# A change to a kernel

A Trainium2 kernel in raw Bass. Each change is traced through the code before it is run; then its result is given, and at the end why.

## The inputs

From the reference program:

~~~python
kernel_name = 'mk_decoder_preln_d1_seqx_r8_5b6403'
~~~

The reference program's inputs, by name, type and shape:

~~~text
x: float32 [32, 128, 128]
ctx_1024: float32 [32, 77, 128]
L0_attn_Wq: float32 [128, 128]
L0_attn_bq: float32 [128]
L0_attn_Wk: float32 [128, 128]
L0_attn_bk: float32 [128]
L0_attn_Wv: float32 [128, 128]
L0_attn_bv: float32 [128]
L0_attn_Wp: float32 [128, 128]
L0_attn_bp: float32 [128]
L0_xattn_Wq: float32 [128, 128]
L0_xattn_bq: float32 [128]
L0_xattn_Wk: float32 [128, 128]
L0_xattn_bk: float32 [128]
L0_xattn_Wv: float32 [128, 128]
L0_xattn_bv: float32 [128]
L0_xattn_Wo: float32 [128, 128]
L0_xattn_bo: float32 [128]
L0_ffn_Wg: float32 [128, 8]
L0_ffn_bg: float32 [8]
L0_ffn_W1: float32 [8, 128, 512]
L0_ffn_b1: float32 [8, 512]
L0_ffn_W2: float32 [8, 512, 128]
L0_ffn_b2: float32 [8, 128]
L0_ffn_gamma: float32 [128]
L0_ffn_beta: float32 [128]
~~~

## The kernel

This version passes the check below. Parts that the changes do not touch are left out, as marked.

~~~python
import concourse.bass as bass
from concourse import mybir
from contextlib import ExitStack
F32 = mybir.dt.float32
F16 = mybir.dt.float16
BF16 = mybir.dt.bfloat16
I32 = mybir.dt.int32
U32 = mybir.dt.uint32
ALU = mybir.AluOpType
ACT = mybir.ActivationFunctionType
AX = mybir.AxisListType
P = 128
SEQS, L, D, LC = 32, 128, 128, 77
H, HD = 16, 8
GS = 4
NG = SEQS // GS
TOK = GS * L
CTOK = GS * LC
NJ, NB = 4, 4
VW = 32
VG = 16
SCALE = 1.0 / 8.0 ** 0.5
EPS = 1e-5
E, HID = 8, 512
NTOK = SEQS * L
TOPK = 2
HC = HID // P
REGION = NTOK + P
ROUND = 8
NT = -(-((NTOK * TOPK) // P + E - 1) // ROUND) * ROUND
# ... lines 31 to 51 stand in the diff
        self.seq = slot - LAG if cross else slot
        self.group, self.i = self.seq // GS, self.seq % GS
        self.keys = LC if cross else L
def steps_of():
    out = []
    for slot in range(SLOTS):
# ... lines 58 to 62 left out
STEPS = steps_of()
NS = len(STEPS)
SELF_STEP = {st.seq: st.at for st in STEPS if not st.cross}
CROSS_STEP = {st.seq: st.at for st in STEPS if st.cross}
def parts_of(st):
    if not st.cross and st.slot < LAG:
        return (0, 1)
    if st.cross and st.slot >= SEQS:
        return (0, 1)
# ... lines 72 to 81 stand in the diff
            if part == 0 and st.cross:
                at = 0
            if at == j and 0 <= g < NG:
                out.append((name, g))
    return out
def places(st, slot, part):
    return st.slot // GS if st.slot % GS == slot and part in parts_of(st) else None
ALL_ITEMS = FIRST_ITEMS + [it for st in STEPS for j in range(NJ) for it in items_at(st, j)]
TAIL_ITEMS = [(name, g) for g in range(NG) for name in ("x3t", "log", "pos") if (name, g) not in ALL_ITEMS]
# ... lines 91 to 94 left out
def decoder_layer(nc, x, ctx_t, w_self, b_self, bp, w_cross, b_cross, bo, wg, bg, w1, b1, w2, b2,
# ... lines 96 to 98 left out
    with stack:
        def sb(name, shape, dt=F32):
            return stack.enter_context(nc.sbuf_tensor(name, shape, dt))
        def pb(name, shape, dt=F32):
            return stack.enter_context(nc.psum_tensor(name, shape, dt))
        def sem(name):
            return stack.enter_context(nc.semaphore(name))
        x_rows = x.rearrange("(g i) l d -> l g i d", i=GS)
        out_rows = out.rearrange("s l d -> l s d")
        routed = nc.dram_tensor("routed", (SPARE + P, PAYW), F32, kind="Internal").ap()
        expert_out = nc.dram_tensor("expert_out", (YROWS + P, D), F32, kind="Internal").ap()
        def parts_in_dram(name, width):
# ... lines 111 to 118 stand in the diff
        bcross = sb("bcross", [P, 3])
        bqk = sb("bqk", [P, 5])
        bqk2 = sb("bqk2", [P, 3])
        cosb = sb("cosb", [P, L])
        sinb = sb("sinb", [P, L])
        onesr = sb("onesr", [P, NB, P], BF16)
        idf = sb("idf", [P, P])
# ... lines 126 to 136 stand in the diff
        ebaser, iota8 = etab[:, 0, :], etab[:, 1, :]
# ... lines 138 to 145 stand in the diff
        rs1 = sb("rs1", [P, GS])
        ve1 = sb("ve1", [P, GS])
        xn1 = sb("xn1", [P, GS, D])
        xc = sb("xc", [P, 2, GS, D])
        xnt = sb("xnt", [P, TOK])
# ... lines 151 to 159 left out
        X1S = 2
        x1 = sb("x1", [P, X1S, D])
        x1c = sb("x1c", [P, RING, D])
        st2 = sb("st2", [P, 2, 6])
# ... lines 164 to 181 stand in the diff
        lg = sb("lg", [P, GS, E])
        top = sb("top", [P, GS, 8])
# ... lines 184 to 194 left out
        slot = sb("slot", [P, GS, E])
# ... lines 196 to 232 left out
        S = [pb(f"S{i}", [P, 512]) for i in range(2)]
        ST = [pb(f"ST{i}", [P, 512]) for i in range(2)]
        AV = pb("AV", [P, 512])
# ... lines 236 to 246 stand in the diff
        s_cb = sem("s_cb")
# ... lines 248 to 255 stand in the diff
        s_ot = sem("s_ot")
        s_w = [sem(f"s_w{i}") for i in range(2)]
        s_wf = [sem(f"s_wf{i}") for i in range(2)]
        s_bvb = sem("s_bvb")
        s_cbp = sem("s_cbp")
        s_raw1 = sem("s_raw1")
# ... lines 262 to 275 left out
        s_x1 = sem("s_x1")
# ... lines 277 to 287 left out
        s_x1c = sem("s_x1c")
        s_none = sem("s_none")
        s_hot = sem("s_hot")
        s_scat = sem("s_scat")
# ... lines 292 to 304 stand in the diff
            eng.compute_val(value)
# ... lines 306 to 343 left out
        s_fin = sem("s_fin")
# ... lines 345 to 358 stand in the diff
        ) + tuple((bqk2[32 * b:32 * b + 32, :], by_row(b_cross, 3, b)) for b in range(NB)) + tuple(
            (onesr[32 * j:32 * j + 32, :, :], ones_rows[32 * j:32 * j + 32, j, :, :]) for j in range(NJ))
        SET_STEPS = 7
# ... lines 362 to 370 stand in the diff
            sp.dma_start(edges[:, :], tile_edge).then_inc(s_edges, 16)
            def weights(e):
                at = slice(e * HID, (e + 1) * HID)
                sp.dma_start(w1s[:, at], w1[e, :, :]).then_inc(s_wts, 16)
# ... lines 375 to 382 stand in the diff
                sp.dma_start(ctxb[:, :], ctx_t[:, g * CTOK:(g + 1) * CTOK]).then_inc(s_ctx, 16)
            def park(name, dram, parts, g):
                sp.wait_ge(s_rep[name], 16 * 4 * g)
                sp.dma_start(dram.rearrange("h p n -> p h n"), parts).then_inc(s_park[name], 16)
            def spread(name, dram, rows, g, first):
                sp.wait_ge(s_park[name], 16 * (g + 1))
# ... lines 389 to 391 left out
            def rows_q(g):
                sp.wait_ge(s_parts, 2 * g + 1)
                park("q", q_parts, rpart[:, 0, :, :], g)
                spread("q", q_parts, qs[:, g % 2, :, :], g, True)
            def rows_k(g):
                sp.wait_ge(s_parts, 2 * g + 2)
                park("k", k_parts, rpart[:, 1, :, :], g)
                spread("k", k_parts, ks[:, g % 2, :, :], g, False)
            def rows_q2(g):
                sp.wait_ge(s_q2lo, g + 1)
                park("q2", q2_parts, q2part[:, :, :], g)
                spread("q2", q2_parts, q2s[:, g % 2, :, :], g, True)
            def rows_k2(g):
                sp.wait_ge(s_k2lo, g + 1)
                park("k2", k2_parts, k2part[:, :, :], g)
                spread("k2", k2_parts, k2s[:, g % 2, :, :], g, False)
            def keep(g):
                sp.wait_ge(s_xn2, CROSS_STEP[g * GS + GS - 1] + 1)
# ... lines 410 to 432 stand in the diff
            for e in range(E):
                c = sp.value_load(countsi[0:1, e:e + 1], min_val=0, max_val=NTOK)
                sp.dma_start(routed[bass.ds(c + e * REGION, P), :], filler[:, :]).then_inc(s_fill, 16)
            sp.wait_ge(s_fill, 16 * (E + 1))
            sp.wait_ge(s_scat, scat_count(NG - 1))
            sp.wait_ge(s_tab, 1)
# ... lines 439 to 462 left out
        def _(pe):
# ... lines 464 to 484 left out
            def scores(st, p):
                scores_ready(st, p)
                for b in range(NB):
# ... lines 488 to 494 stand in the diff
                if beside:
                    scores_ready(beside, j)
                rows = slice(32 * j, 32 * j + 32)
# ... lines 498 to 504 stand in the diff
                last.then_inc(s_st, 1)
            def values(st, m):
                if m == 0 and st.at:
                    pe.wait_ge(s_ot, st.at)
                pe.wait_ge(s_exp, NJ * st.at + 2 * m + 2)
                v = va2 if st.cross else va
                for second in range(2):
                    for pair in range(2):
                        for j in (2 * m, 2 * m + 1):
                            b, c = 2 * pair + second, 2 * (j % 2) + pair
                            at = VW * (st.i * H + NB * j + b) + VG * (1 - second)
# ... lines 516 to 538 stand in the diff
                if c > 1:
                    pe.wait_ge(s_wf[bank], c - 1)
                if name == "xnt":
                    pe.wait_ge(s_xn1, g * GS + GS)
                    for i in range(GS):
                        last = tr(w[:, i * L:(i + 1) * L], xn1[:, i, :], idf[:, :])
                elif name in ("q", "rq", "k", "rk"):
                    fb, fc = item("xnt", g)
                    pe.wait_ge(s_wf[fb], fc)
                    if g == 0:
                        pe.wait_ge(s_perm, 4)
# ... lines 550 to 556 stand in the diff
                        pe.wait_ge(s_perm, 6)
# ... lines 558 to 569 stand in the diff
                    last = mm(w[:, :], wqk2[:, 0, :], x2t[:, :], start=True, stop=True)
                elif name == "x3t":
                    pe.wait_ge(s_xn2, CROSS_STEP[g * GS + GS - 1] + 1)
                    for i in range(GS):
                        last = tr(w[:, i * L:(i + 1) * L], pay[:, g % 2, i, 0, 0:D], idf[:, :])
                elif name == "log":
                    fb, fc = item("x3t", g)
                    pe.wait_ge(s_wf[fb], fc)
                    for i in range(GS):
                        last = mm(w[:, i * E:(i + 1) * E], xn3t[:, i * L:(i + 1) * L], wgs[:, :], start=True, stop=True)
                else:
# ... lines 581 to 584 left out
                    for i in range(1, GS):
                        mm(w[:, i * E:GS * E], onesb[:, :], hb[:, 0:GS - i, :].rearrange("p i e -> p (i e)"),
                           start=False, stop=False)
                    for i in range(GS):
                        last = mm(w[:, i * E:(i + 1) * E], onesb[:, :], seenb[:, :], start=False, stop=(i == GS - 1))
# ... lines 590 to 626 stand in the diff
            mm(S[0][:, 0:E], onesb[:, :], seenb[:, :], start=True, stop=False)
            for i in range(GS):
                last = mm(S[0][:, 0:E], onesb[:, :], hotb[:, i, :], start=False, stop=(i == GS - 1))
            last.then_inc(s_cnt, 1)
# ... lines 631 to 670 left out
            for n in range(CHUNKS):
                for k in range(TOPK):
                    pe.wait_ge(s_y2[k][n % 4], 16 * (n // 4 + 1))
                    last = mm(SUM[n % 4][:, :], idf[:, :], y2[n % 4][:, k, :], start=False, stop=(k == TOPK - 1))
                last.then_inc(s_add, 1)
# ... lines 676 to 678 left out
        def _(act):
            act.wait_ge(s_ready, 1)
            act.activation(gexp[:, :], half[:, :], ACT.Copy)
            def move(dst, src, s, **kw):
# ... lines 683 to 700 stand in the diff
                    act.wait_ge(s_park["q" if k == 0 else "k"], 16 * g)
                act.activation(rpart[:, k, 0, :], ra[:, k, :], ACT.Copy).then_inc(s_rhi, 1)
            def work(name, g):
                bank, c = item(name, g)
# ... lines 705 to 722 left out
                elif name == "q2":
                    if g:
                        act.wait_ge(s_park["q2"], 16 * g)
                    act.activation(q2part[:, 0, :], w[:, :], ACT.Identity, bias=bqk2[:, 0:1]).then_inc(s_q2hi, 1)
                elif name == "x3t":
                    move(xn3t[:, :], w[:, :], s_wf[bank])
                    act.activation(pay[:, g % 2, :, 1, 0:D], pay[:, g % 2, :, 0, 0:D], ACT.Copy).then_inc(s_copy, 1)
# ... lines 730 to 756 stand in the diff
                work(name, g)
                if name in ("rq", "rk"):
                    high_part(0, ("rq", "rk").index(name))
# ... lines 760 to 771 stand in the diff
                    gate(g)
            act.activation(onormt[:, 0:GS], half[:, :], ACT.Gelu)
            act.wait_ge(s_tab, 1)
            def turn(m, c, has):
                if has(1):
# ... lines 777 to 781 left out
                    for q in range(HC):
                        last = act.activation(ht[:, k, q, :], S[k][:, q * P:(q + 1) * P], ACT.Gelu,
# ... lines 784 to 793 left out
        def _(dve):
            V = nc.vector
            dve.wait_ge(s_ready, 1)
            def bias_rows():
                dve.wait_ge(s_const, 16 * len(CONSTS))
# ... lines 799 to 833 stand in the diff
                else:
                    dve.wait_ge(s_xfree, st.group + 1)
# ... lines 836 to 845 stand in the diff
                dve.wait_ge(s_raw2, n + 1)
                V.bn_aggr(mv2[:, n % 2, :], st2[:, n % 2, :]).then_inc(s_x1, 1)
            def work(name, g):
                bank, c = item(name, g)
# ... lines 850 to 892 left out
            def mark(g):
                n = 2 * GS
                dve.wait_ge(s_route, g * CHOOSE + n)
                routed_step(g, n + 1, V.tensor_copy(topf[:, :, :], topi[:, :, 0:TOPK]))
                routed_step(g, n + 2, V.tensor_tensor(
                    hot[:, :, :, :], iota8.unsqueeze(1).unsqueeze(1).to_broadcast([P, GS, TOPK, E]),
                    topf[:, :, :].unsqueeze(3).to_broadcast([P, GS, TOPK, E]), ALU.is_equal))
                V.tensor_tensor(hotb[:, :, :], hot[:, :, 0, :], hot[:, :, 1, :], ALU.add).then_inc(s_hot, 1)
                V.tensor_tensor(gap[:, :], top[:, :, 1], top[:, :, 0], ALU.subtract).then_inc(s_gap, 1)
# ... lines 902 to 906 left out
            def place_last():
# ... lines 908 to 913 left out
                bank, c = item("pos", NG - 1)
                dve.wait_ge(s_wf[bank], c)
# ... lines 916 to 918 left out
                dve.wait_ge(s_scat, scat_count(NG - 2))
                V.tensor_copy(dest[:, :, :], destf[:, :, :])
                dve.wait_ge(s_gexp, NG)
# ... lines 922 to 943 stand in the diff
            normed_group(0)
# ... lines 945 to 956 stand in the diff
            for name, g in TAIL_ITEMS:
                if name == "pos":
                    mark(g)
# ... lines 960 to 1048 left out
        def _(pool):
# ... lines 1050 to 1061 left out
            def set_up_later():
# ... lines 1063 to 1066 left out
                G.memset(pay[:, :, :, :, :], 0.0).then_inc(s_none, 1)
                pool.wait_ge(s_none, 4)
                G.tensor_copy(seenb[:, :], seen[:, :]).then_inc(s_seen, 1)
            def norm_group(g):
                pool.wait_ge(s_st1, g * GS + GS)
                G.tensor_scalar(ve1[:, :], mv1[:, :, 1], EPS, None, ALU.add).then_inc(s_nrm1, 1)
                pool.wait_ge(s_nrm1, g * 2 + 1)
# ... lines 1074 to 1080 stand in the diff
                    bank, c = item(name, g)
                    pool.wait_ge(s_wf[bank], c)
                G.tensor_tensor(ra[:, k, :], ra[:, k, :], rb[:, k, :], ALU.add).then_inc(s_sum, 1)
            def low_part(g, k):
                pool.wait_ge(s_rhi, 2 * g + k + 1)
                G.tensor_tensor(rpart[:, k, 1, :], ra[:, k, :], rpart[:, k, 0, :], ALU.subtract).then_inc(s_parts, 1)
            def norm_instance(st):
                n = st.at
                mean, var = mv2[:, n % 2, 0:1], mv2[:, n % 2, 1:2]
                pool.wait_ge(s_x1, n + 1)
                G.tensor_scalar(ve2[:, :], var, EPS, None, ALU.add).then_inc(s_nrm2, 1)
                pool.wait_ge(s_nrm2, 2 * n + 1)
# ... lines 1093 to 1102 stand in the diff
                        if g == 0:
                            pool.wait_ge(s_none, 4)
                        if g >= 2:
                            pool.wait_ge(s_scat, scat_count(g - 2))
                            pool.wait_ge(s_keep[g % 2], 16 * (g // 2))
                    G.tensor_scalar(pay[:, st.group % 2, st.i, 0, 0:D], x2all[:, st.seq * D:(st.seq + 1) * D], mean, rs2[:, :],
                                    ALU.subtract, ALU.mult).then_inc(s_xn2, 1)
            PLACE = 10
            def place_tokens(g):
# ... lines 1112 to 1137 left out
                G.tensor_copy(dest[:, :, :], destf[:, :, :]).then_inc(s_pay, 1)
                assert n == PLACE
            def scatter(g, some):
                pool.wait_ge(s_pay, g + 1)
                for i in some:
                    for k in range(TOPK):
# ... lines 1144 to 1179 stand in the diff
            pool.wait_ge(s_x1, NS)
            for k in range(2):
                pool.wait_ge(s_keep[k], 16 * NG // 2)
            pool.wait_ge(s_fill, 16 * (E + 1))
            for n in range(CHUNKS):
                r = x2all[:, n * FC * D:(n + 1) * FC * D].rearrange("p (s d) -> p s d", d=D)
                G.tensor_tensor(r, r, betar[:, :].unsqueeze(1).to_broadcast([P, FC, D]), ALU.add).then_inc(s_xb, 1)
# ... lines 1187 to 1213 left out
          "row_id", "tile_edge", "fill")
# ... lines 1215 to 1249 left out
    rows = np.zeros((P, NJ, NB, P), bf16)
# ... lines 1251 to 1275 left out
~~~

## The check

Each version is built for the chip and then run in the instruction-level simulator with its race detector on. The run must end, and the outputs must be finite and agree with the reference within bounds. A version can fail by a data race, a semaphore race, a deadlock, NaN or inf, wrong values, a read of memory that it has not written, or a refusal by the build. The simulator fills memory that was never written with NaN and refuses most reads of bytes that still belong to an earlier tile. The race detector takes semaphore waits and drains, with what follows from them, as order. Queue order serves between TensorE's matmuls and transposes, except in the row-tile case below; on another engine it does not order a compute instruction's write after an earlier compute instruction's read, whatever the distance. It also counts as data races, when nothing orders them, two engines on one PSUM bank and 32-partition quadrant, reads included; two matmuls from different row tiles of one tiling mode into one bank and quadrant; and two Pool instructions in which different Q7 cores both read or both write the same 16 partitions, the cores being counted from each operand's start partition. A wait on an engine's compute instruction covers its earlier compute instructions. Most reads of SBUF or PSUM bytes last written under another tensor's name are refused, padding included.

## Change 1, to the kernel above

~~~diff
--- before.py
+++ after.py
@@ -31,21 +31,19 @@
 PAYW = D + 2
 SPARE = E * REGION
 YROWS = TOPK * NTOK
-LAG = 6
-CTXS = 2
+LAG = 10
+AHEAD = 2
+RING = 12
 PERIOD = {
-    (0, 0): [(1, "k2", -1)],
-    (0, 1): [(1, "v2", -1), (3, "x2t", -1)],
-    (1, 0): [(0, "q2", -1), (2, "xnt", 1)],
-    (1, 1): [(2, "q", 1), (2, "rq", 1), (2, "k", 1), (2, "rk", 1)],
-    (2, 0): [],
-    (2, 1): [(1, "v", 1), (3, "x3t", -2)],
-    (3, 0): [(2, "log", -2)],
-    (3, 1): [(1, "pos", -2)],
+    (0, 0): [(0, "q", 1), (1, "rq", 1), (2, "k", 1), (3, "rk", 1)],
+    (0, 1): [(1, "pos", -4), (2, "v", 1)],
+    (1, 1): [(0, "x2t", -1)],
+    (2, 0): [(0, "q2", -1), (2, "k2", -1)],
+    (2, 1): [(1, "v2", -1)],
+    (3, 1): [(0, "x3t", -3), (2, "xnt", 2), (3, "log", -3)],
 }
 SLOTS = SEQS + LAG
-LAST = {SEQS: [(0, "x2t"), (1, "k2"), (2, "q2"), (3, "v2")], SEQS + 1: []}
-FIRST_ITEMS = [(name, 0) for name in ("xnt", "q", "rq", "k", "rk", "v")]
+FIRST_ITEMS = [(name, 0) for name in ("xnt", "q", "rq", "k", "rk", "v")] + [("xnt", 1)]
 class Step:
     def __init__(self, at, slot, cross):
         self.at, self.slot, self.cross = at, slot, cross
@@ -72,10 +70,8 @@
     return (1,) if st.cross else (0,)
 def items_at(st, j):
     out = []
-    if st.slot in LAST:
-        return [(name, NG - 1) for at, name in LAST[st.slot] if at == j]
     for part in parts_of(st):
-        for at, name, ahead in PERIOD[(st.slot % GS, part)]:
+        for at, name, ahead in PERIOD.get((st.slot % GS, part), []):
             g = st.slot // GS + ahead
             if part == 1 and not st.cross:
                 at = NJ - 1
@@ -111,8 +107,8 @@
             return nc.dram_tensor(name, (2, P, width), F16, kind="Internal").ap()
         q_parts, k_parts = parts_in_dram("q_parts", TOK), parts_in_dram("k_parts", TOK)
         q2_parts, k2_parts = parts_in_dram("q2_parts", TOK), parts_in_dram("k2_parts", CTOK)
-        wself = sb("wself", [P, 6, D])
-        wcross = sb("wcross", [P, 4, D])
+        wself = sb("wself", [P, 2, D])
+        wcross = sb("wcross", [P, 2, D])
         wqk = sb("wqk", [P, 4, D])
         wqk2 = sb("wqk2", [P, 2, D])
         bself = sb("bself", [P, 5])
@@ -126,11 +122,8 @@
         idb = sb("idb", [P, P], BF16)
         upperb = sb("upperb", [P, P], BF16)
         onesb = sb("onesb", [P, P], BF16)
-        bprow = sb("bprow", [P, D])
-        borow = sb("borow", [P, D])
         cself = sb("cself", [P, D])
         ccross = sb("ccross", [P, D])
-        bvb = sb("bvb", [P, 2, P])
         wgs = sb("wgs", [P, E])
         bgrow = sb("bgrow", [P, E])
         etab = sb("etab", [P, 2, E])
@@ -138,8 +131,7 @@
         rowid = sb("rowid", [P, SEQS, TOPK], I32)
         half = sb("half", [P, GS])
         free_mark = sb("free_mark", [P, 1])
-        RING = 2 * GS
-        xin = sb("xin", [P, GS, D])
+        xin = sb("xin", [P, 2, GS, D])
         ctxb = sb("ctxb", [P, CTOK])
         st1 = sb("st1", [P, GS, 6])
         mv1 = sb("mv1", [P, GS, 2])
@@ -164,18 +156,20 @@
         mv2 = sb("mv2", [P, 2, 2])
         ve2 = sb("ve2", [P, 1])
         rs2 = sb("rs2", [P, 1])
-        xn2 = sb("xn2", [P, RING, D])
+        xn2 = sb("xn2", [P, 2 * GS, D])
         x2t = sb("x2t", [P, TOK])
         q2part = sb("q2part", [P, 2, TOK], F16)
         q2s = sb("q2s", [P, 2, NB, TOK], F16)
-        nmp = sb("nmp", [P, NJ, 32], BF16)
-        nmt = sb("nmt", [P, P], BF16)
+        nmp = sb("nmp", [P, 2, NJ, 32], BF16)
+        nmt = sb("nmt", [P, 2, P], BF16)
         prob = sb("prob", [P, NJ, NB * L])
         ots = sb("ots", [P, 2 * L])
         rden = sb("rden", [P, H])
         onorm = sb("onorm", [P, H, HD])
         onormt = sb("onormt", [P, L])
         x2all = sb("x2all", [P, SEQS * D])
+        raw = x2all[:, 0:10 * D].rearrange("p (k d) -> p k d", d=D)
+        wraw, wraw2, bprow, borow, bvb = raw[:, 0:4, :], raw[:, 4:6, :], raw[:, 6, :], raw[:, 7, :], raw[:, 8:10, :]
         xn3all = sb("xn3all", [P, SEQS * D])
         xn3t = sb("xn3t", [P, TOK])
         pay = sb("pay", [P, 2, GS, TOPK, PAYW])
@@ -236,11 +230,12 @@
         SM = pb("SM", [P, 512])
         W = [pb(f"W{i}", [P, 512]) for i in range(2)]
         SUM = (S[0], S[1], ST[0], ST[1])
-        SMb = SM[:, 0:64].bitcast(BF16)
+        SUMS, MAXT = AV[:, 0:2 * L], AV[:, 2 * L:2 * L + 64].bitcast(BF16)
+        TURNED, ROWS, PROJ = SM[:, 0:2 * L], SM[:, 2 * L:3 * L], SM[:, 3 * L:4 * L]
         s_ready = sem("s_ready")
         s_first = sem("s_first")
         s_const = sem("s_const")
-        s_x = sem("s_x")
+        s_x = [sem(f"s_xin{i}") for i in range(2)]
         s_ctx = sem("s_ctx")
         s_set = sem("s_set")
         s_perm = sem("s_perm")
@@ -248,8 +243,14 @@
         s_xfree = sem("s_xfree")
         s_S = sem("s_S")
         s_max = sem("s_max")
-        s_sm = sem("s_sm")
-        s_smf = sem("s_smf")
+        s_maxt = sem("s_maxt")
+        s_nmt = sem("s_nmt")
+        s_turned = sem("s_turned")
+        s_onorm = sem("s_onorm")
+        s_rows = sem("s_rows")
+        s_onormt = sem("s_onormt")
+        s_proj = sem("s_proj")
+        s_res = sem("s_res")
         s_st = sem("s_st")
         s_exp = sem("s_exp")
         s_av = sem("s_av")
@@ -292,13 +293,11 @@
         s_out = sem("s_out")
         s_park = {name: sem(f"s_park_{name}") for name in ("q", "k", "q2", "k2")}
         s_rep = {name: sem(f"s_rep_{name}") for name in ("q", "k", "q2", "k2")}
+        WARM = 40
         def row_tile(p):
             return (p + 1) % NJ
-        def sm_count(what, s):
-            if what == "maxima":
-                return 1 if s == 0 else 4 * s - 2
-            c = {"sums": 3, "normed": 4, "projected": 5}[what] + 4 * s
-            return c - 1 if s == NS - 1 else c
+        def near(st, n):
+            return STEPS[st.at + n] if 0 <= st.at + n < NS else None
         def scat_count(g):
             return 16 * (GS * TOPK * (g + 1) + 1)
         def wait_alone(eng, s, value):
@@ -345,14 +344,14 @@
         def by_row(vector, width, b):
             return vector.rearrange("(j b d) n -> b j d n", j=NJ, b=NB)[b]
         FIRST = (
-            (idf[:, :], ident), (wself[:, :, :], w_self), (bself[:, :], b_self), (cosb[:, :], cos_t),
+            (idf[:, :], ident), (wraw, w_self[:, 0:4, :]), (wself[:, :, :], w_self[:, 4:6, :]), (bself[:, :], b_self), (cosb[:, :], cos_t),
             (sinb[:, :], sin_t),
         ) + tuple((bqk[32 * b:32 * b + 32, :], by_row(b_self, 5, b)) for b in range(NB))
         CONSTS = (
-            (idb[:, :], ident_bf), (wcross[:, :, :], w_cross),
+            (idb[:, :], ident_bf), (wraw2, w_cross[:, 0:2, :]), (wcross[:, :, :], w_cross[:, 2:4, :]),
             (bcross[:, :], b_cross), (upperb[:, :], upper), (etab[:, :, :], ebase), (wgs[:, :], wg),
-            (rowid[:, :, :], row_id), (bprow[:, :], bp.partition_broadcast(P)),
-            (borow[:, :], bo.partition_broadcast(P)), (bgrow[:, :], bg.partition_broadcast(P)),
+            (rowid[:, :, :], row_id), (bprow, bp.partition_broadcast(P)),
+            (borow, bo.partition_broadcast(P)), (bgrow[:, :], bg.partition_broadcast(P)),
             (b1s[:, :], b1),
             (b2row[:, :], b2.rearrange("e d -> (e d)").partition_broadcast(P)),
             (gammar[:, :], gamma.partition_broadcast(P)), (betar[:, :], beta.partition_broadcast(P)),
@@ -362,9 +361,10 @@
         block = stack.enter_context(nc.Block())
         @block.sync
         def _(sp):
-            sp.dma_start(xin[:, :, :], x_rows[:, 0, :, :]).then_inc(s_x, 16)
+            sp.dma_start(xin[:, 0, :, :], x_rows[:, 0, :, :]).then_inc(s_x[0], 16)
             for dst, src in FIRST:
                 sp.dma_start(dst, src).then_inc(s_first, 16)
+            sp.dma_start(xin[:, 1, :, :], x_rows[:, 1, :, :]).then_inc(s_x[1], 16)
             for dst, src in CONSTS:
                 sp.dma_start(dst, src).then_inc(s_const, 16)
             sp.dma_start(ctxb[:, :], ctx_t[:, 0:CTOK]).then_inc(s_ctx, 16)
@@ -375,8 +375,8 @@
                 sp.dma_start(w2s[:, at].rearrange("p (c d) -> p c d", d=D),
                              w2[e, :, :].rearrange("(c p) d -> p c d", p=P)).then_inc(s_wts, 16)
             def load_x(g):
-                sp.wait_ge(s_xfree, g)
-                sp.dma_start(xin[:, :, :], x_rows[:, g, :, :]).then_inc(s_x, 16)
+                sp.wait_ge(s_xfree, g - 1)
+                sp.dma_start(xin[:, g % 2, :, :], x_rows[:, g, :, :]).then_inc(s_x[g % 2], 16)
             def load_ctx(g):
                 bank, c = item("v2", g - 1)
                 sp.wait_ge(s_w[bank], c)
@@ -410,23 +410,23 @@
                 at = slice(g * GS * D, (g + 1) * GS * D)
                 sp.dma_start(xn3all[:, at].rearrange("p (i d) -> p i d", d=D), pay[:, g % 2, :, 0, 0:D]).then_inc(s_keep[g % 2], 16)
             rows_q(0)
-            load_x(1)
             rows_k(0)
+            load_x(2)
             for e in range(E):
                 weights(e)
             for p in range(SLOTS // GS + 1):
+                if p + 1 < NG:
+                    rows_q(p + 1)
+                    rows_k(p + 1)
+                if p + 3 < NG:
+                    load_x(p + 3)
                 if 0 <= p - 1 < NG:
+                    rows_q2(p - 1)
                     rows_k2(p - 1)
                     if p < NG:
                         load_ctx(p)
-                    rows_q2(p - 1)
-                if p + 1 < NG:
-                    rows_q(p + 1)
-                    if p + 2 < NG:
-                        load_x(p + 2)
-                    rows_k(p + 1)
-                if 0 <= p - 2 < NG:
-                    keep(p - 2)
+                if 0 <= p - 3 < NG:
+                    keep(p - 3)
             sp.wait_ge(s_scat, 16)
             sp.dma_start(routed[SPARE:SPARE + P, :], filler[:, :]).then_inc(s_fill, 16)
             sp.wait_ge(s_cnti, 1)
@@ -488,7 +488,7 @@
                     score(st, p, b)
             def shifted(st, j, beside=None):
                 if j == 0:
-                    pe.wait_ge(s_smf, sm_count("maxima", st.at))
+                    pe.wait_ge(s_nmt, st.at + 1)
                 c = NJ * st.at + j + 1
                 if c > 2:
                     pe.wait_ge(s_exp, c - 2)
@@ -498,7 +498,7 @@
                 for b in range(NB):
                     o = ST[j % 2][0:st.keys, b * L:(b + 1) * L]
                     q, k = heads_of(st, j, b)
-                    mm(o, onesr[rows, b, 0:st.keys], nmt[rows, :], start=True, stop=False)
+                    mm(o, onesr[rows, b, 0:st.keys], nmt[rows, st.at % 2, :], start=True, stop=False)
                     if beside:
                         score(beside, j, b)
                     last = mm(o, k, q, start=False, stop=True)
@@ -516,23 +516,23 @@
                             last = mm(AV[32 * c:32 * c + 32, m * L:(m + 1) * L], v[0:st.keys, st.group % 2, at:at + VW],
                                       prob[0:st.keys, j, b * L:(b + 1) * L], start=(second == 0), stop=(second == 1))
                 last.then_inc(s_av, 1)
-            def small(what, st):
-                c = sm_count(what, st.at)
-                if c > 1:
-                    pe.wait_ge(s_smf, c - 1)
-                if what == "maxima":
-                    pe.wait_ge(s_max, NJ * st.at + NJ)
-                    tr(SMb, nmp[:, :, :].rearrange("p j c -> p (j c)"), idb[:, :]).then_inc(s_sm, 1)
-                elif what == "sums":
-                    pe.wait_ge(s_ot, st.at + 1)
-                    for m in range(2):
-                        last = tr(SM[:, m * L:(m + 1) * L], ots[:, m * L:(m + 1) * L], idf[:, :])
-                    last.then_inc(s_sm, 1)
-                elif what == "normed":
-                    tr(SM[:, 0:L], onorm[:, :, :].rearrange("p h c -> p (h c)"), idf[:, :]).then_inc(s_sm, 1)
-                else:
-                    w = wcross[:, 3, :] if st.cross else wself[:, 5, :]
-                    mm(SM[:, 0:D], onormt[:, :], w, start=True, stop=True).then_inc(s_sm, 1)
+            def maxima_turned(st):
+                pe.wait_ge(s_max, NJ * st.at + NJ)
+                tr(MAXT, nmp[:, st.at % 2, :, :].rearrange("p j c -> p (j c)"), idb[:, :]).then_inc(s_maxt, 1)
+            def sums_turned(st):
+                pe.wait_ge(s_ot, st.at + 1)
+                for m in range(2):
+                    last = tr(TURNED[:, m * L:(m + 1) * L], ots[:, m * L:(m + 1) * L], idf[:, :])
+                last.then_inc(s_turned, 1)
+            def rows_turned(st):
+                pe.wait_ge(s_onorm, st.at + 1)
+                tr(ROWS, onorm[:, :, :].rearrange("p h c -> p (h c)"), idf[:, :]).then_inc(s_rows, 1)
+            def projected(st):
+                pe.wait_ge(s_onormt, st.at + 1)
+                if st.at:
+                    pe.wait_ge(s_res, st.at)
+                w = wcross[:, 1, :] if st.cross else wself[:, 1, :]
+                mm(PROJ, onormt[:, :], w, start=True, stop=True).then_inc(s_proj, 1)
             def work(name, g):
                 bank, c = item(name, g)
                 w = W[bank]
@@ -550,7 +550,7 @@
                     last = mm(w[:, :], wqk[:, ("q", "rq", "k", "rk").index(name), :], xnt[:, :], start=True, stop=True)
                 elif name == "v":
                     for i in range(GS):
-                        last = mm(w[:, i * D:(i + 1) * D], xnt[:, i * L:(i + 1) * L], wself[:, 4, :], start=True, stop=True)
+                        last = mm(w[:, i * D:(i + 1) * D], xnt[:, i * L:(i + 1) * L], wself[:, 0, :], start=True, stop=True)
                 elif name == "k2":
                     pe.wait_ge(s_ctx, g * 16 + 16)
                     if g == 0:
@@ -558,12 +558,12 @@
                     last = mm(w[:, 0:CTOK], wqk2[:, 1, :], ctxb[:, :], start=True, stop=True)
                 elif name == "v2":
                     for i in range(GS):
-                        last = mm(w[0:LC, i * D:(i + 1) * D], ctxb[:, i * LC:(i + 1) * LC], wcross[:, 2, :],
+                        last = mm(w[0:LC, i * D:(i + 1) * D], ctxb[:, i * LC:(i + 1) * LC], wcross[:, 0, :],
                                   start=True, stop=True)
                 elif name == "x2t":
                     pe.wait_ge(s_xn2, SELF_STEP[g * GS + GS - 1] + 1)
                     for i in range(GS):
-                        last = tr(w[:, i * L:(i + 1) * L], xn2[:, (g * GS + i) % RING, :], idf[:, :])
+                        last = tr(w[:, i * L:(i + 1) * L], xn2[:, (g * GS + i) % (2 * GS), :], idf[:, :])
                 elif name == "q2":
                     fb, fc = item("x2t", g)
                     pe.wait_ge(s_wf[fb], fc)
@@ -590,37 +590,50 @@
                 last.then_inc(s_w[bank], 1)
             def dense(n):
                 for _ in range(n):
-                    mm(AV[:, 2 * L:4 * L], idb[:, :], onesr[:, 0:2, :].rearrange("p b c -> p (b c)"), start=True, stop=True)
-            def step(st, before, after):
+                    mm(AV[:, 320:512], idb[:, :], onesr[:, :, :].rearrange("p b c -> p (b c)")[:, 0:192], start=True, stop=True)
+            def step(st):
+                after, before, last = near(st, AHEAD), near(st, -1), near(st, -2)
                 for j in range(NJ):
                     shifted(st, j, beside=after if j < NJ - 1 else None)
-                    if before and j < 3:
-                        small(("sums", "normed", "projected")[j], before)
-                    if j == 2:
+                    if j == 0 and last:
+                        projected(last)
+                    if j == 1:
+                        if before:
+                            values(before, 1)
+                        if near(st, 1):
+                            maxima_turned(near(st, 1))
+                    if j == 2 and before:
+                        sums_turned(before)
+                    if j == 3:
                         if after:
                             scores(after, 3)
                         values(st, 0)
+                        if before:
+                            rows_turned(before)
                     for name, g in items_at(st, j):
                         work(name, g)
                     dense(2)
-                if after:
-                    small("maxima", after)
-                values(st, 1)
             for name, g in FIRST_ITEMS:
                 work(name, g)
             pe.wait_ge(s_const, 16 * len(CONSTS))
             pe.wait_ge(s_bvb, 2)
-            mm(S[0][:, 0:D], bvb[:, 0, :], wself[:, 5, :], start=True, stop=True).then_inc(s_cbp, 1)
-            mm(S[1][:, 0:D], bvb[:, 1, :], wcross[:, 3, :], start=True, stop=True).then_inc(s_cbp, 1)
+            mm(S[0][:, 0:D], bvb[:, 0, :], wself[:, 1, :], start=True, stop=True).then_inc(s_cbp, 1)
+            mm(S[1][:, 0:D], bvb[:, 1, :], wcross[:, 1, :], start=True, stop=True).then_inc(s_cbp, 1)
             pe.wait_ge(s_set, SET_STEPS)
             pe.wait_ge(s_cb, 2)
-            for p in range(NJ):
-                scores(STEPS[0], p)
-            small("maxima", STEPS[0])
+            dense(WARM)
+            for st in STEPS[0:AHEAD]:
+                for p in range(NJ):
+                    scores(st, p)
+                if st.at == 0:
+                    maxima_turned(st)
             for st in STEPS:
-                step(st, STEPS[st.at - 1] if st.at else None, STEPS[st.at + 1] if st.at + 1 < NS else None)
-            for what in ("sums", "normed", "projected"):
-                small(what, STEPS[-1])
+                step(st)
+            projected(STEPS[-2])
+            values(STEPS[-1], 1)
+            sums_turned(STEPS[-1])
+            rows_turned(STEPS[-1])
+            projected(STEPS[-1])
             for name, g in TAIL_ITEMS:
                 work(name, g)
             pe.wait_ge(s_max, NS * NJ)
@@ -683,18 +696,22 @@
                 act.activation(dst, src, ACT.Copy).then_inc(s, 1)
             def exps(st, j):
                 act.wait_ge(s_st, NJ * st.at + j + 1)
-                if st.at:
+                if st.at and j % 2 == 0:
                     act.wait_ge(s_av, 2 * (st.at - 1) + j // 2 + 1)
                 act.activation(prob[0:st.keys, j, :], ST[j % 2][0:st.keys, :], ACT.Exp, scale=SCALE).then_inc(s_exp, 1)
-            def small(what, st):
-                act.wait_ge(s_sm, sm_count(what, st.at))
-                if what == "maxima":
-                    move(nmt[:, :], SMb, s_smf)
-                else:
-                    move(onormt[:, :], SM[:, 0:L], s_smf)
+            def maxima_out(st):
+                act.wait_ge(s_maxt, st.at + 1)
+                move(nmt[:, st.at % 2, :], MAXT, s_nmt)
             def sums_out(st):
                 act.wait_ge(s_av, 2 * st.at + 2)
-                move(ots[:, :], AV[:, 0:2 * L], s_ot)
+                if st.at:
+                    act.wait_ge(s_turned, st.at)
+                move(ots[:, :], SUMS, s_ot)
+            def rows_out(st):
+                act.wait_ge(s_rows, st.at + 1)
+                if st.at:
+                    act.wait_ge(s_proj, st.at)
+                move(onormt[:, :], ROWS, s_onormt)
             def high_part(g, k):
                 act.wait_ge(s_sum, 2 * g + k + 1)
                 if g:
@@ -730,27 +747,29 @@
             def gate(g):
                 act.wait_ge(s_gap, g + 1)
                 act.activation(gexp[:, :], gap[:, :], ACT.Exp).then_inc(s_gexp, 1)
-            def step(st, before, after):
-                if before:
-                    sums_out(before)
+            def step(st):
+                after, before, last = near(st, 1), near(st, -1), near(st, -2)
+                if last:
+                    rows_out(last)
                 for j in range(NJ):
                     exps(st, j)
-                    if j == 1 and before:
-                        small("normed", before)
+                    if j == 1:
+                        if before:
+                            sums_out(before)
+                        if after:
+                            maxima_out(after)
+                    if j == 0 and (p := places(st, 0, 1)) is not None and p + 1 < NG:
+                        high_part(p + 1, 0)
+                    if j == 3 and (p := places(st, 0, 1)) is not None and p + 1 < NG:
+                        high_part(p + 1, 1)
+                    if j == 2 and (p := places(st, 0, 1)) is not None and 0 <= p - 4 < NG:
+                        gate(p - 4)
                     for name, g in items_at(st, j):
                         work(name, g)
-                    if j == 1 and (p := places(st, 2, 0)) is not None and p + 1 < NG:
-                        high_part(p + 1, 0)
-                    if j == 2 and (p := places(st, 2, 1)) is not None and p + 1 < NG:
-                        high_part(p + 1, 1)
-                    if j == 1 and (p := places(st, 3, 1)) is not None and 0 <= p - 2 < NG:
-                        gate(p - 2)
-                if after:
-                    small("maxima", after)
             act.wait_ge(s_first, 16 * len(FIRST))
             for k in range(4):
                 act.activation(wqk[:, k, :].rearrange("p (b j d) -> p b j d", b=NB, j=NJ),
-                               wself[:, k, :].rearrange("p (j b d) -> p b j d", j=NJ, b=NB), ACT.Copy).then_inc(s_perm, 1)
+                               wraw[:, k, :].rearrange("p (j b d) -> p b j d", j=NJ, b=NB), ACT.Copy).then_inc(s_perm, 1)
             for name, g in FIRST_ITEMS:
                 if name == "v":
                     act.wait_ge(s_set, SET_STEPS)
@@ -760,12 +779,13 @@
             act.wait_ge(s_const, 16 * len(CONSTS))
             for k in range(2):
                 act.activation(wqk2[:, k, :].rearrange("p (b j d) -> p b j d", b=NB, j=NJ),
-                               wcross[:, k, :].rearrange("p (j b d) -> p b j d", j=NJ, b=NB), ACT.Copy).then_inc(s_perm, 1)
-            small("maxima", STEPS[0])
+                               wraw2[:, k, :].rearrange("p (j b d) -> p b j d", j=NJ, b=NB), ACT.Copy).then_inc(s_perm, 1)
+            maxima_out(STEPS[0])
             for st in STEPS:
-                step(st, STEPS[st.at - 1] if st.at else None, STEPS[st.at + 1] if st.at + 1 < NS else None)
+                step(st)
+            rows_out(STEPS[-2])
             sums_out(STEPS[-1])
-            small("normed", STEPS[-1])
+            rows_out(STEPS[-1])
             for name, g in TAIL_ITEMS:
                 work(name, g)
                 if name == "log":
@@ -799,35 +819,39 @@
                 V.tensor_scalar(bvb[:, 0, :], idf[:, :], 0.0, bself[:, 4:5], ALU.mult, ALU.add).then_inc(s_bvb, 1)
                 V.tensor_scalar(bvb[:, 1, :], idf[:, :], 0.0, bcross[:, 2:3], ALU.mult, ALU.add).then_inc(s_bvb, 1)
                 dve.wait_ge(s_cbp, 2)
-                V.tensor_tensor(cself[:, :], S[0][:, 0:D], bprow[:, :], ALU.add).then_inc(s_cb, 1)
-                V.tensor_tensor(ccross[:, :], S[1][:, 0:D], borow[:, :], ALU.add).then_inc(s_cb, 1)
+                V.tensor_tensor(cself[:, :], S[0][:, 0:D], bprow, ALU.add).then_inc(s_cb, 1)
+                V.tensor_tensor(ccross[:, :], S[1][:, 0:D], borow, ALU.add).then_inc(s_cb, 1)
             def statistics(g):
-                dve.wait_ge(s_x, g * 16 + 16)
+                dve.wait_ge(s_x[g % 2], (g // 2) * 16 + 16)
                 for i in range(GS):
-                    V.bn_stats(st1[:, i, :], xin[:, i, :]).then_inc(s_raw1, 1)
+                    V.bn_stats(st1[:, i, :], xin[:, g % 2, i, :]).then_inc(s_raw1, 1)
                 dve.wait_ge(s_raw1, g * GS + GS)
                 for i in range(GS):
                     V.bn_aggr(mv1[:, i, :], st1[:, i, :]).then_inc(s_st1, 1)
             def normed_group(g):
                 dve.wait_ge(s_nrm1, g * 2 + 2)
                 for i in range(GS):
-                    V.tensor_scalar(xn1[:, i, :], xin[:, i, :], mv1[:, i, 0:1], rs1[:, i:i + 1],
+                    V.tensor_scalar(xn1[:, i, :], xin[:, g % 2, i, :], mv1[:, i, 0:1], rs1[:, i:i + 1],
                                     ALU.subtract, ALU.mult).then_inc(s_xn1, 1)
             def maxima(st, p):
                 dve.wait_ge(s_S, NJ * st.at + p + 1)
-                V.tensor_reduce(nmp[:, row_tile(p), 0:NB], S[p % 2][:, 0:NB * st.keys].rearrange("p (b k) -> p b k", b=NB),
+                if p == 0 and st.at >= 2:
+                    dve.wait_ge(s_maxt, st.at - 1)
+                V.tensor_reduce(nmp[:, st.at % 2, row_tile(p), 0:NB], S[p % 2][:, 0:NB * st.keys].rearrange("p (b k) -> p b k", b=NB),
                                 AX.X, ALU.max, negate=True).then_inc(s_max, 1)
             def norm_rows(st):
-                dve.wait_ge(s_sm, sm_count("sums", st.at))
-                o = SM[:, 0:2 * L].rearrange("p (h c) -> p h c", c=VG)
+                dve.wait_ge(s_turned, st.at + 1)
+                if st.at:
+                    dve.wait_ge(s_rows, st.at)
+                o = TURNED.rearrange("p (h c) -> p h c", c=VG)
                 V.reciprocal(rden[:, :], o[:, :, HD:HD + 1].rearrange("p h c -> p (h c)")).then_inc(s_rden, 1)
                 dve.wait_ge(s_rden, st.at + 1)
                 V.tensor_tensor(onorm[:, :, :], o[:, :, 0:HD],
-                                rden[:, :].unsqueeze(2).to_broadcast([P, H, HD]), ALU.mult).then_inc(s_smf, 1)
+                                rden[:, :].unsqueeze(2).to_broadcast([P, H, HD]), ALU.mult).then_inc(s_onorm, 1)
             def row_of(st):
                 return x2all[:, st.seq * D:(st.seq + 1) * D] if st.cross else x1[:, st.seq % X1S, :]
             def residual(st):
-                dve.wait_ge(s_sm, sm_count("projected", st.at))
+                dve.wait_ge(s_proj, st.at + 1)
                 if st.cross:
                     dve.wait_ge(s_x1c, st.seq + 1)
                     more = x1c[:, st.seq % RING, :]
@@ -836,10 +860,10 @@
                     if st.seq >= X1S:
                         dve.wait_ge(s_x1c, st.seq - X1S + 1)
                     more = xc[:, st.group % 2, st.i, :]
-                V.tensor_tensor(row_of(st), SM[:, 0:D], more, ALU.add).then_inc(s_smf, 1)
+                V.tensor_tensor(row_of(st), PROJ, more, ALU.add).then_inc(s_res, 1)
             def residual_statistics(st):
                 n = st.at
-                dve.wait_ge(s_smf, sm_count("projected", n))
+                dve.wait_ge(s_res, n + 1)
                 V.bn_stats(st2[:, n % 2, :], row_of(st)).then_inc(s_raw2, 1)
                 if n >= 2:
                     dve.wait_ge(s_xn2, n - 1)
@@ -922,22 +946,23 @@
                 did(V.tensor_scalar(gden[:, :], gexp[:, :], 1.0, None, ALU.add))
                 did(V.reciprocal(pay[:, (NG - 1) % 2, :, 0, D], gden[:, :]))
                 V.tensor_tensor(pay[:, (NG - 1) % 2, :, 1, D], gexp[:, :], pay[:, (NG - 1) % 2, :, 0, D], ALU.mult).then_inc(s_pay, 1)
-            def step(st, before, after):
+            def step(st):
+                after, before, last = near(st, AHEAD), near(st, -1), near(st, -2)
                 for j in range(NJ):
+                    if j == 3 and before:
+                        norm_rows(before)
                     if after:
                         maxima(after, j)
-                    if before and j == 0:
-                        norm_rows(before)
-                    if before and j == 2:
-                        residual(before)
-                    if before and j == 3:
-                        residual_statistics(before)
-                    if j == 1 and (p := places(st, 0, 0)) is not None and p + 1 < NG:
-                        statistics(p + 1)
-                    if j == 2 and (p := places(st, 0, 1)) is not None and p + 1 < NG:
-                        normed_group(p + 1)
-                    if j == len(parts_of(st)) - 1 and (p := places(st, 3, 1)) is not None and 0 <= p - 2 < NG:
-                        mark(p - 2)
+                    if j == 1 and last:
+                        residual(last)
+                    if j == 2 and last:
+                        residual_statistics(last)
+                    if j == 1 and (p := places(st, 2, 0)) is not None and p + 2 < NG:
+                        statistics(p + 2)
+                    if j == 2 and (p := places(st, 3, 0)) is not None and p + 2 < NG:
+                        normed_group(p + 2)
+                    if j == 0 and (p := places(st, 0, 1)) is not None and 0 <= p - 4 < NG:
+                        mark(p - 4)
                     for name, g in items_at(st, j):
                         work(name, g)
             statistics(0)
@@ -945,12 +970,17 @@
             dve.wait_ge(s_first, 16 * len(FIRST))
             for name, g in FIRST_ITEMS:
                 work(name, g)
+            statistics(1)
+            normed_group(1)
             bias_rows()
             dve.wait_ge(s_set, SET_STEPS)
-            for p in range(NJ):
-                maxima(STEPS[0], p)
+            for st in STEPS[0:AHEAD]:
+                for p in range(NJ):
+                    maxima(st, p)
             for st in STEPS:
-                step(st, STEPS[st.at - 1] if st.at else None, STEPS[st.at + 1] if st.at + 1 < NS else None)
+                step(st)
+            residual(STEPS[-2])
+            residual_statistics(STEPS[-2])
             norm_rows(STEPS[-1])
             residual(STEPS[-1])
             residual_statistics(STEPS[-1])
@@ -1074,7 +1104,7 @@
                 G.tensor_tensor(rs1[:, :], ve1[:, :], half[:, :], ALU.pow).then_inc(s_nrm1, 1)
             def add_bias(g):
                 pool.wait_ge(s_xn1, g * GS + GS)
-                G.tensor_tensor(xc[:, g % 2, :, :], xin[:, :, :], cself[:, :].unsqueeze(1).to_broadcast([P, GS, D]),
+                G.tensor_tensor(xc[:, g % 2, :, :], xin[:, g % 2, :, :], cself[:, :].unsqueeze(1).to_broadcast([P, GS, D]),
                                 ALU.add).then_inc(s_xfree, 1)
             def turned(g, k):
                 for name in (("q", "rq"), ("k", "rk"))[k]:
@@ -1093,10 +1123,9 @@
                 G.tensor_tensor(rs2[:, :], ve2[:, :], half[:, 0:1], ALU.pow).then_inc(s_nrm2, 1)
                 pool.wait_ge(s_nrm2, 2 * n + 2)
                 if not st.cross:
-                    at = st.seq % RING
-                    G.tensor_scalar(xn2[:, at, :], x1[:, st.seq % X1S, :], mean, rs2[:, :],
+                    G.tensor_scalar(xn2[:, st.seq % (2 * GS), :], x1[:, st.seq % X1S, :], mean, rs2[:, :],
                                     ALU.subtract, ALU.mult).then_inc(s_xn2, 1)
-                    G.tensor_tensor(x1c[:, at, :], x1[:, st.seq % X1S, :], ccross[:, :], ALU.add).then_inc(s_x1c, 1)
+                    G.tensor_tensor(x1c[:, st.seq % RING, :], x1[:, st.seq % X1S, :], ccross[:, :], ALU.add).then_inc(s_x1c, 1)
                 else:
                     if st.i == 0:
                         g = st.group
@@ -1144,36 +1173,40 @@
                         pool.indirect_dma_start(
                             out=routed, out_offset=bass.IndirectOffsetOnAxis(ap=dest[:, i, k:k + 1].bitcast(U32), axis=0),
                             in_=pay[:, g % 2, i, k, :], in_offset=None, bounds_check=SPARE - 1, oob_is_err=False).then_inc(s_scat, 16)
-            def step(st, before):
+            def step(st):
+                if near(st, -3):
+                    norm_instance(near(st, -3))
+                if (p := places(st, 2, 1)) is not None and p + 2 < NG:
+                    norm_group(p + 2)
+                if (p := places(st, 1, 0)) is not None and p + 1 < NG:
+                    low_part(p + 1, 1)
+                    add_bias(p + 1)
                 if (p := places(st, 0, 0)) is not None and p + 1 < NG:
-                    norm_group(p + 1)
-                if before:
-                    norm_instance(before)
+                    turned(p + 1, 0)
                 if (p := places(st, 0, 1)) is not None and p + 1 < NG:
-                    add_bias(p + 1)
-                if (p := places(st, 1, 1)) is not None and p + 1 < NG:
-                    turned(p + 1, 0)
-                if (p := places(st, 2, 0)) is not None and p + 1 < NG:
                     low_part(p + 1, 0)
                     turned(p + 1, 1)
-                if (p := places(st, 2, 1)) is not None and p + 1 < NG:
-                    low_part(p + 1, 1)
-                if (p := places(st, 3, 1)) is not None and 0 <= p - 2 < NG:
-                    place_tokens(p - 2)
-                if (p := places(st, 0, 0)) is not None and 0 <= p - 3 < NG:
-                    scatter(p - 3, (0, 1))
-                if (p := places(st, 0, 1)) is not None and 0 <= p - 3 < NG:
-                    scatter(p - 3, (2, 3))
+                if (p := places(st, 1, 1)) is not None and 0 <= p - 4 < NG:
+                    place_tokens(p - 4)
+                if (p := places(st, 2, 0)) is not None and 0 <= p - 4 < NG:
+                    scatter(p - 4, (0, 1))
+                if (p := places(st, 3, 0)) is not None and 0 <= p - 4 < NG:
+                    scatter(p - 4, (2, 3))
             norm_group(0)
             set_up()
             for k in range(2):
                 turned(0, k)
                 low_part(0, k)
+            norm_group(1)
             set_up_later()
             pool.wait_ge(s_cb, 2)
             add_bias(0)
             for st in STEPS:
-                step(st, STEPS[st.at - 1] if st.at else None)
+                step(st)
+            norm_instance(STEPS[-3])
+            scatter(NG - 2, (0, 1))
+            norm_instance(STEPS[-2])
+            scatter(NG - 2, (2, 3))
             norm_instance(STEPS[-1])
             pool.wait_ge(s_copy, NG)
             scatter(NG - 1, range(GS))
~~~

### Trace

1. Inventory, in diff order.
- Schedule: LAG 6→10, AHEAD=2, RING=12, a new PERIOD, LAST removed, and `("xnt", 1)` appended to FIRST_ITEMS. `items_at` uses `.get`.
- `wself` and `wcross` shrink to two slices. `wraw, wraw2, bprow, borow, bvb` become views of `x2all[:, 0:10*D]`.
- `xin` gets two slots, `xn2` is 2*GS, and `nmp`/`nmt` get two slots.
- PSUM: MAXT moves to AV columns 256..319. TURNED, ROWS and PROJ share SM. `dense` writes AV 320..511.
- Semaphores: `s_sm`/`s_smf` are replaced by s_maxt, s_nmt, s_turned, s_onorm, s_rows, s_onormt, s_proj, s_res. `s_x` becomes a pair.
- SP: the order of loads, parks and keeps changes.
- PE: `small` is split into four functions, `step` is reordered, and WARM dense matmuls are added.
- ACT: `exps` waits on s_av only for even j. maxima_out, sums_out and rows_out are placed anew.
- DVE: maxima run two steps ahead, and the residual runs two steps behind.
- Pool: `norm_instance` runs three steps behind, placement and scatter move, and a tail is added.

2. Views on `x2all`. Does the first cross residual overwrite staged weights still being read? Cross steps start at slot 10. ACT reads `wraw2` into `wqk2`, incrementing `s_perm`. PE item k2 for g=0 falls at slot 6 (slot%4==2, part 0, ahead -1) and holds `pe.wait_ge(s_perm, 6)`. The bprow/borow reads are on DVE before `s_cb`, and PE waits `s_cb` 2 before its steps. The residual waits `s_proj`, which is later on PE. The reads are therefore covered, and all accesses use the name x2all.

3. `xin`, two slots. `load_x(2)` waits `s_xfree` 1, which is add_bias(0), the last reader of slot 0. `load_x(3)` waits 2, which is add_bias(1). normed_group(g) precedes add_bias(g) through s_xn1. Slot 1 at g=1 is counted on its own semaphore, `s_x[1]` at 16. Both the reuse and the counts are consistent.

4. `nmp`/`nmt`, two slots. maxima(st,0) for at≥2 waits `s_maxt, st.at - 1`, the transpose of step at-2, which used the same slot. `nmt[at%2]` is rewritten by maxima_out(at+1) at ACT j=1 of step at. Its old content belongs to step at-1, whose last shifted matmul precedes the `s_st` of step at, on which exps(st,1) waited. Both slots close.

5. `prob` and `exps`. At odd j no s_av wait remains. j=1 follows j=0 on the same queue, and j=0 waited `2*(at-1)+1`; that value covers values(before,0), the reader of prob 0 and 1. j=3 is covered the same way by j=2. ACT has really performed the wait, so later ACT instructions inherit it.

6. The AV bank during step 0. PE at j=1 runs shifted(0,1), then `maxima_turned(near(st, 1))`, which waits `s_max` ≥ 8, writes MAXT and increments `s_maxt` to 2. The items of (0, j=1) follow, then `dense(2)`, which writes `AV[:, 320:512]` with no wait. ACT at j=1 runs exps(0,1), then maxima_out(STEPS[1]): `act.wait_ge(s_maxt, 2)` and a read of MAXT in AV. Does anything put dense after that read, or the read after dense? Dense carries no semaphore ACT waits on before the read, and PE's first wait on the read is `pe.wait_ge(s_nmt, 2)` at shifted(STEPS[1], 0). The next PE waits are s_exp 1 and 2 for j=2 and j=3. Those exps come before maxima_out on ACT, so they do not cover it. values(st,0) at j=3 also writes AV and waits `s_exp` 2, again before maxima_out. An item at j=1, if any, waits on an s_wf. In step 0 the printed PERIOD has for (0,0), j=1 the item rq with g=1, whose W bank wait cites an earlier evacuation, and at most ACT's earlier work. So dense and the ACT read are unordered. AV is one 2 KiB bank, both accesses cover 128 partitions, and the check counts two engines in one bank and quadrant even at disjoint columns. The Trainium skill's PSUM page says the same of the hardware: disjoint columns of one bank still collide.

7. Step 1 and a middle step. PE at j=1 issues values(before,1), incrementing s_av to 2*at, and immediately the MAXT transpose, whose `s_max` was met during earlier DVE work. ACT's `sums_out(before)` waits `s_av` 2*at (and from step 2 on `s_turned` at-1, an older transpose) and reads SUMS in the same AV bank. The next PE wait for it is `pe.wait_ge(s_ot, st.at + 1)` in sums_turned, at j=2. MAXT and two dense matmuls lie between. This is a second unordered pair in every step. In the old code small("sums") waited `s_ot` at j=0 before the first dense, and MAXT lay in SM, serialised by s_smf; both orders have gone.

8. SM bank. projected(last) runs at PE j=0, and DVE's residual(last) reads PROJ at j=1. PE's sums_turned(before) at j=2 writes TURNED after waiting only s_ot. PE waits on `s_res` only at the next projected. ACT's s_ot increment does not follow from the DVE residual. Does the beside wait on maxima cover it? In DVE order maxima(after,1) precedes residual at j=1. maxima(after,2) follows it, but PE's wait for that is hidden in scores_ready and, with two S banks, at p=3 would look back to p=1. This pair therefore also looks open, less certainly.

9. Hang check before that point. `("xnt", 1)` is in FIRST_ITEMS, while DVE calls statistics(1) and normed_group(1) after its own loop over those items. If DVE evacuated xnt it would wait on itself. The branch that evacuates xnt is left out, so no verdict rests on it. Pool's norm_group(1) waits `s_st1` 8, which statistics(1) supplies, and its s_nrm1 4 releases normed_group(1). In step 0, maxima_out(STEPS[1]) waits s_maxt 2, which PE issues after shifted(0,1) with no dependence on that ACT read. No cycle shows.

10. Tail. PE does projected(-2), values(-1,1), sums_turned, rows_turned, projected. ACT does rows_out(-2), sums_out(-1), rows_out(-1), and DVE does residual(-2) then norm_rows(-1). The waits match in order. Pool flushes scatter(NG-2) before the last group.

11. Weighing. The AV-bank conflict of steps 6 and 7 comes from printed lines, exists from the first step, and needs no unseen code. The SM pair of step 8 is a further instance. The hidden xnt branch leaves a small chance of a hang. The forecast is a PSUM bank data race, between PE's dense or MAXT writes and ACT's reads of AV.

Verdict before the run: it fails with a data race (chance of passing: 7 in 100).

### Result

The version failed with a data race.

~~~text
PsumBankConflict: PSUM bank conflict (core 0): Activation READ(AV) and the earlier PE WRITE(AV) both use PSUM bank 4, partitions 0-31, and nothing orders them: the earlier instruction is PE instruction #137 and engine Activation is only synchronized with PE instructions through #120.
Prior Instruction I-1049 :  PE Matmult out=[dt.float32@AV_set+320:[[512, 128], [1, 192]]] in=[dt.bfloat16@onesr_set:[[512, 128], [1, 192]], dt.bfloat16@idb_set:[[128, 128], [1, 128]]] start_tensor_calc=True stop_tensor_calc=True tile_size=(128, 128) tile_position=(0, 0) 
Current Instruction I-8666 : ACT Activation wait:S[s_maxt]>=2 out=[dt.bfloat16@nmt_set+128:[[256, 128], [1, 128]]] in=[dt.bfloat16@AV_set+512:[[1024, 128], [1, 128]], 0, 1, 0] func=ActivationFunctionType.Copy  update:S[s_nmt]++1
~~~

## Trying a fix

Step 6 found it: PE's `dense` write at AV+320 (#137) and ACT's `maxima_out` read at AV+512, waiting `s_maxt` 2, share bank 4; PE is known only through #120. Steps 7 and 8 name the sibling pairs. Reusing `xc` and placing x3t slip likewise.

~~~diff
--- before.py
+++ after.py
@@ -41,5 +41,5 @@
     (2, 0): [(0, "q2", -1), (2, "k2", -1)],
     (2, 1): [(1, "v2", -1)],
-    (3, 1): [(0, "x3t", -3), (2, "xnt", 2), (3, "log", -3)],
+    (3, 1): [(2, "x3t", -3), (2, "xnt", 2), (3, "log", -3)],
 }
 SLOTS = SEQS + LAG
@@ -521,4 +521,6 @@
                 tr(MAXT, nmp[:, st.at % 2, :, :].rearrange("p j c -> p (j c)"), idb[:, :]).then_inc(s_maxt, 1)
             def sums_turned(st):
+                if st.at:
+                    pe.wait_ge(s_res, st.at)
                 pe.wait_ge(s_ot, st.at + 1)
                 for m in range(2):
@@ -599,8 +601,11 @@
                         projected(last)
                     if j == 1:
+                        dense(2)
                         if before:
                             values(before, 1)
                         if near(st, 1):
                             maxima_turned(near(st, 1))
+                    if j == 2 and near(st, 1):
+                        pe.wait_ge(s_nmt, st.at + 2)
                     if j == 2 and before:
                         sums_turned(before)
@@ -613,5 +618,6 @@
                     for name, g in items_at(st, j):
                         work(name, g)
-                    dense(2)
+                    if j != 1:
+                        dense(2)
             for name, g in FIRST_ITEMS:
                 work(name, g)
@@ -755,8 +761,8 @@
                     exps(st, j)
                     if j == 1:
+                        if after:
+                            maxima_out(after)
                         if before:
                             sums_out(before)
-                        if after:
-                            maxima_out(after)
                     if j == 0 and (p := places(st, 0, 1)) is not None and p + 1 < NG:
                         high_part(p + 1, 0)
@@ -1104,4 +1110,6 @@
                 G.tensor_tensor(rs1[:, :], ve1[:, :], half[:, :], ALU.pow).then_inc(s_nrm1, 1)
             def add_bias(g):
+                if g >= 2:
+                    pool.wait_ge(s_res, SELF_STEP[(g - 1) * GS - 1] + 1)
                 pool.wait_ge(s_xn1, g * GS + GS)
                 G.tensor_tensor(xc[:, g % 2, :, :], xin[:, g % 2, :, :], cself[:, :].unsqueeze(1).to_broadcast([P, GS, D]),
~~~

At j=1 dense now precedes values and MAXT; ACT reads both after `s_maxt`, and PE writes AV again after `s_nmt` and `s_ot`. `s_res` closes SM, and orders `add_bias(2)` after the residual of step 3. At slot 35, x3t at j=0 would await `s_xn2` from a DVE step needing PE's j=2 scores; j=2 breaks that cycle. Hidden waits, fitted to the old lag, remain the risk. Chance of passing: 66 in 100.

The patched version passed the check.

The pass confirms the patch as a whole; it was not run on a chip. By the code it cures the AV and SM pairs. The `xc` wait and the x3t move were not tested alone, and the latter guesses at the left-out `steps_of`. "ACT reads both after `s_maxt`" fails in the last step and for the `sums_out` after the loop, where it waits on `s_av` and `s_turned` but not on `s_maxt`, harmlessly. Given up: `sums_turned` no longer overlaps the residual of two steps back.

## Why change 1 failed

The rule is in the check and in the Trainium skill's PSUM page: two engines may not use one bank and quadrant together, even at disjoint columns. The page measured a hardware error and wrong reads, so a chip is harmed too. Formerly `SMb` lay in SM under `s_smf`, and `small("sums")` waited `s_ot` before the step's first dense.

The trace in hindsight. Step 6 decided it, naming dense against ACT's `MAXT` read. Step 4 names the wrong slot: `maxima_out(at+1)` rewrites `nmt[(at+1)%2]`, not `nmt[at%2]`; its conclusion holds, since that slot's old content is that of step at-1. Step 7 is false in "a second unordered pair in every step": step 0 has no `before`, so that pair begins at step 1. From there on it follows from the printed code. Step 8's SM pair also rests on the left-out `scores_ready`. Neither got its own run. The trace did not look at the reuse of `xc` or at x3t in slot 35, which the patch also changes. Step 9 left open whether `("xnt", 1)` hangs. The message settles that: ACT had reached `maxima_out(STEPS[1])`, so it did not.

To carry over. When a PSUM tile moves into a bank that filler matmuls also write, check that each filler is ordered against every other engine's reads and writes of that bank in the quadrants they share, whatever the columns.
